# A change to a kernel

A Trainium2 kernel in Tile for eight cores. Each change is traced through the code before it is run; then its result is given, and at the end why.

## The inputs

From the reference program:

~~~python
kernel_name = 'mk_metaformer_d1_conv_nchw512_r4_4e329b'
~~~

The reference program's inputs, by name, type and shape, before any split over the cores:

~~~text
x: bfloat16 [4, 128, 32, 32]
L0_conv_w_scale1: bfloat16 [32, 128, 1, 1]
L0_conv_gn1_g: bfloat16 [32]
L0_conv_gn1_b: bfloat16 [32]
L0_conv_w_cata: bfloat16 [9, 32, 3, 3]
L0_conv_w_catb: bfloat16 [9, 32, 3, 3]
L0_conv_w_catc: bfloat16 [9, 32, 3, 3]
L0_conv_w_catd: bfloat16 [9, 32, 3, 3]
L0_conv_w_scale2: bfloat16 [32, 160, 1, 1]
L0_conv_gn2_g: bfloat16 [32]
L0_conv_gn2_b: bfloat16 [32]
L0_conv_w_scale3: bfloat16 [128, 32, 1, 1]
L0_conv_gn3_g: bfloat16 [128]
L0_conv_gn3_b: bfloat16 [128]
L0_ffn_gate_w: bfloat16 [8, 128]
L0_ffn_w1: bfloat16 [8, 512, 128]
L0_ffn_b1: bfloat16 [8, 512]
L0_ffn_w2: bfloat16 [8, 128, 512]
L0_ffn_b2: bfloat16 [8, 128]
~~~

## The kernel

This version passes the check below.

~~~python
import numpy as np
import ml_dtypes
import concourse.bass as bass
import concourse.tile as tile
from concourse import mybir
from concourse.libnrt import (
    PhysicalAddress,
    get_dma_mask_from_physical,
    logical_to_physical_core_id,
)
BF = mybir.dt.bfloat16
F32 = mybir.dt.float32
AF = mybir.ActivationFunctionType
OP = mybir.AluOpType
AX = mybir.AxisListType
DILS = (1, 4, 8, 12)
GROUPS = [list(range(8))]
def input_shard_spec():
    return {"x": (("core_a", "core_b"), None, None, None)}
def _bf(a):
    return np.ascontiguousarray(a).astype(ml_dtypes.bfloat16)
def _const_a():
    p = np.arange(128)
    return _bf(np.concatenate([np.eye(128), np.eye(128) - 1.0 / 128, np.full((128, 128), 1.0 / 128)], axis=1))
def _const_b():
    p = np.arange(128)
    g1 = (p[:, None] % 32 == p[None, :] % 32) / 1024.0
    g2 = (p[:, None] // 4 == p[None, :] // 4) / 8.0
    g3 = (p[:, None] // 4 == p[None, :] // 4) / 4.0
    segm = np.broadcast_to((np.arange(32) % 8 != 0) * 1.0, (128, 32))
    bm = (p[:, None] % 4 == np.arange(4)[None, :]) * 1.0
    return _bf(np.concatenate([g1, g2, g3, segm, bm], axis=1))
def _const_w():
    ewc = np.zeros((36, 4, 4, 4, 9))
    for d in range(4):
        for k in range(9):
            for b in range(4):
                ewc[9 * d + k, b, d, b, k] = 1.0
    ew2 = np.zeros((36, 4, 32, 4))
    for o in range(32):
        for b in range(4):
            ew2[o, b, o, b] = 1.0
    return _bf(np.concatenate([ewc.reshape(36, 576), ew2.reshape(36, 512)], axis=1))
def _const_m():
    q = np.eye(128).reshape(128, 4, 32)
    z = np.zeros((128, 32))
    return _bf(
        np.stack(
            [
                np.concatenate([q[:, 0], q[:, 1], z, z, q[:, 2], q[:, 3]], axis=1),
                np.concatenate([q[:, 2], q[:, 3], q[:, 0], q[:, 1], z, z], axis=1),
            ]
        )
    )
def _win(t, i, j, d):
    slot = 4 + (i - 1) * (4 if d == 1 else d // 4)
    c = 12 + (j - 1) * d
    return t[:, slot, c : c + 32, :].rearrange("p c r -> p (c r)")
def kernel(tc, ins, outs):
    nc = tc.nc
    with (
        tc.sbuf_pool(name="sb", bufs=1) as sb,
        tc.psum_pool(name="pwt", bufs=1) as pwt,
    ):
        gath = sb.tile([128, 4, 8, 128], BF, name="gath")
        yx = sb.tile([128, 130], F32, name="yx")
        with tc.collective(
            replica_groups=GROUPS, shared_outs=[gath[:], yx[:]], sems=5
        ) as cc:
            with tc.manual_schedule(
                engines={mybir.EngineType.PE, mybir.EngineType.Activation, mybir.EngineType.DVE}
            ):
                _body(tc, nc, ins, outs[0], sb, pwt, gath, yx, cc)
def _arms(tc):
    for arm in tc.SwitchCoreId([mybir.EngineType.Pool]):
        rank = arm.logical % 8
        base = arm.logical - rank
        def route(r):
            phys = logical_to_physical_core_id(base + r, arm.node_id_4)
            pa = PhysicalAddress.from_phys(phys)
            return pa.pnc, pa.rid, get_dma_mask_from_physical(arm.pa.phys, phys)
        def mask_between(r, s):
            a = logical_to_physical_core_id(base + r, arm.node_id_4)
            b = logical_to_physical_core_id(base + s, arm.node_id_4)
            return get_dma_mask_from_physical(a, b)
        yield rank, route, mask_between
def _body(tc, nc, ins, out, sb, pwt, gath, yx, cc):
    V, S, G, T = nc.vector, nc.scalar, nc.gpsimd, nc.tensor
    ca_d = nc.inline_tensor(_const_a(), name="kca")
    cb_d = nc.inline_tensor(_const_b(), name="kcb")
    cw_d = nc.inline_tensor(_const_w(), name="kcw")
    cm_d = nc.inline_tensor(_const_m(), name="kcm")
    x0 = ins["x"][0]
    xw = sb.tile([128, 2, 512], BF, name="xw")
    xo = sb.tile([128, 512], BF, name="xo")
    ca = sb.tile([128, 384], BF, name="ca")
    cb = sb.tile([128, 384 + 36], BF, name="cb")
    cw = sb.tile([36, 1088], BF, name="cw")
    mk = sb.tile([128, 192], BF, name="mk")
    w1c = sb.tile([32, 128], BF, name="w1c")
    wc = sb.tile([36, 288], BF, name="wc")
    w2c = sb.tile([32, 160], BF, name="w2c")
    w3c = sb.tile([128, 32], BF, name="w3c")
    prm = sb.tile([128, 6], BF, name="prm")
    w1s = sb.tile([128, 8, 4, 128], BF, name="w1s")
    w2s = sb.tile([128, 8, 512], BF, name="w2s")
    gw = sb.tile([8, 128], BF, name="gw")
    b2s = sb.tile([8, 128], BF, name="b2s")
    b1s = sb.tile([128, 8, 4], BF, name="b1s")
    xdw = sb.tile([128, 9, 56, 4], BF, name="xdw")
    tb = sb.tile([128, 512], BF, name="tb")
    eps = sb.tile([128, 2], F32, name="eps")
    eps2 = sb.tile([128, 2], F32, name="eps2")
    wz = sb.tile([128, 1], BF, name="wz")
    V.memset(wz[:], 0.0)
    for s in range(2):
        nc.sync.dma_start(
            out=xw[:, s, :].rearrange("p (r c) -> p r c", r=16), in_=x0[:, 16 * s : 16 * s + 16, :]
        )
    S.dma_start(out=ca[:], in_=ca_d[:, :])
    S.dma_start(out=w1c[:], in_=ins["L0_conv_w_scale1"][:, :, 0, 0])
    S.dma_start(out=cb[:], in_=cb_d[:, :])
    S.dma_start(out=cw[:], in_=cw_d[:, :])
    S.preload_act_table_set("natural_log_exp_and_others")
    pid = nc.sync.partition_id()
    half = nc.sync.snap(pid % 2)
    for q, n in enumerate("abcd"):
        nc.sync.dma_start(
            out=wc[9 * q : 9 * q + 9, :],
            in_=ins["L0_conv_w_cat" + n][:, :, :, :].rearrange("k c i j -> k (c i j)"),
        )
    nc.sync.dma_start(out=w2c[:], in_=ins["L0_conv_w_scale2"][:, :, 0, 0])
    nc.sync.dma_start(out=mk[:], in_=cm_d[bass.ds(half, 1), :, :].rearrange("a p i -> (a p) i"))
    for q, n in enumerate(("gn1_g", "gn1_b", "gn2_g", "gn2_b")):
        src = ins["L0_conv_" + n][:]
        G.dma_start(
            out=prm[:, q : q + 1],
            in_=bass.AP(src.tensor, src.offset, [[0, 4], [1, 32], [1, 1]] if q < 2 else [[1, 32], [0, 4], [1, 1]]),
        )
    for q, n in enumerate(("gn3_g", "gn3_b")):
        G.dma_start(out=prm[:, 4 + q : 5 + q], in_=ins["L0_conv_" + n][:].unsqueeze(1))
    for hh in range(2):
        e0 = 4 * hh
        nc.sync.dma_start(
            out=w2s[:, e0 : e0 + 4], in_=ins["L0_ffn_w2"][e0 : e0 + 4].rearrange("e d h -> d e h")
        )
    for hh in range(2):
        e0 = 4 * hh
        nc.sync.dma_start(
            out=w1s[:, e0 : e0 + 4],
            in_=ins["L0_ffn_w1"][e0 : e0 + 4].rearrange("e (p j) d -> p e j d", j=4),
        )
    G.dma_start(out=b1s[:], in_=ins["L0_ffn_b1"][:, :].rearrange("e (p j) -> p e j", j=4))
    G.dma_start(out=gw[:], in_=ins["L0_ffn_gate_w"][:, :])
    G.dma_start(out=w3c[:], in_=ins["L0_conv_w_scale3"][:, :, 0, 0])
    G.dma_start(out=b2s[:], in_=ins["L0_ffn_b2"][:, :])
    nc.sync.dma_start(
        out=xo[:].rearrange("p (r c) -> p r c", r=16), in_=x0[:, bass.ds(half * 16, 16), :]
    )
    V.memset(eps[:, 0:1], 1e-6)
    V.memset(eps[:, 1:2], 1e-5)
    V.memset(eps2[:, 0:1], 0.0)
    V.memset(eps2[:, 1:2], 1e-5)
    V.memset(xdw[:, :, 0:12, :], 0.0)
    V.memset(xdw[:, :, 44:56, :], 0.0)
    V.memset(tb[96:128, :], 1.0)
    ident = ca[:, 0:128]
    center = ca[:, 128:256]
    ones = ca[:, 256:384]
    segm = cb[:, 384:416]
    bm = cb[:, 416:420]
    ewc = cw[:, 0:576].rearrange("p (b n) -> p b n", b=4)
    ew2 = cw[:, 576:1088].rearrange("p (b n) -> p b n", b=4)
    gs = sb.tile([128, 3, 128], F32, name="gs")
    prf = sb.tile([128, 6], F32, name="prf")
    G.tensor_copy(prf[:], prm[:])
    w1m = sb.tile([128, 8, 4, 128], BF, name="w1m")
    gn = sb.tile([8, 128], BF, name="gn")
    w3r = sb.tile([128, 32, 4], BF, name="w3r")
    for e in range(8):
        G.tensor_sub(
            w1m[:, e, :, 0:127], w1s[:, e, :, 0:127], w1s[:, e, :, 127:128].to_broadcast([128, 4, 127])
        )
        G.tensor_copy(w1m[:, e, :, 127:128], b1s[:, e, :].unsqueeze(2))
        if e == 0:
            G.tensor_scalar(gn[:], gw[:, 127:128].to_broadcast([8, 128]), -1.0, 0.0, OP.mult, OP.add)
            G.tensor_copy(w3r[:], w3c[:].unsqueeze(2).to_broadcast([128, 32, 4]))
    w1t = sb.tile([128, 32], BF, name="w1t")
    w1h = sb.tile([128, 32], BF, name="w1h")
    w1l = sb.tile([128, 32], BF, name="w1l")
    wcd = sb.tile([128, 9, 144], BF, name="wcd")
    w2b = sb.tile([128, 5, 128], BF, name="w2b")
    w3t = sb.tile([128, 4, 128], BF, name="w3t")
    gwt = sb.tile([128, 8], BF, name="gwt")
    w1T = sb.tile([128, 8, 4, 128], BF, name="w1T")
    w2T = sb.tile([128, 8, 4, 128], BF, name="w2T")
    todo = [(1, e) for e in range(8)] + [(0, e) for e in range(8)]
    def copy(eng, o, i):
        (V.tensor_copy if eng == "V" else S.copy)(o, i)
    def fill(engs):
        for eng in engs:
            if not todo:
                return
            which, e = todo.pop(0)
            wq = pp.tile([128, 4, 128], BF, name="wq", tag="wt", bufs=2)
            for j in range(4):
                src = w2s[:, e, :].rearrange("p (h j) -> p h j", j=4)[:, :, j] if which else w1m[:, e, j, :]
                T.transpose(wq[:, j, :], src, ident)
            copy(eng, (w2T if which else w1T)[:, e], wq[:])
    def prep_wc(g, eng):
        wq = pp.tile([128, 512], F32, name="wq", tag="wt", bufs=2)
        for u in range(3):
            tap = 3 * g + u
            a = wc[:, tap : tap + 1]
            lt = bass.AP(a.tensor, a.offset, [list(a.ap[0]), [9, 32]])
            for b in range(4):
                T.matmul(
                    wq[32 * b : 32 * b + 32, 144 * u : 144 * u + 144],
                    lhsT=lt,
                    rhs=ewc[0:36, b, :],
                    start=True,
                    stop=True,
                    tile_position=(0, 32 * b),
                )
        copy(eng, wcd[:, 3 * g : 3 * g + 3, :].rearrange("p t n -> p (t n)"), wq[:, 0:432])
    def prep_w2(qs, eng):
        wq = pp.tile([128, 512], F32, name="wq", tag="wt", bufs=2)
        for u, q in enumerate(qs):
            for b in range(4):
                T.matmul(
                    wq[32 * b : 32 * b + 32, 128 * u : 128 * u + 128],
                    lhsT=w2c[:, 32 * q : 32 * q + 32],
                    rhs=ew2[0:32, b, :],
                    start=True,
                    stop=True,
                    tile_position=(0, 32 * b),
                )
        n = len(qs)
        copy(eng, w2b[:, qs[0] : qs[0] + n, :].rearrange("p q n -> p (q n)"), wq[:, 0 : 128 * n])
    def prep_w3(eng):
        wq = pp.tile([128, 512], F32, name="wq", tag="wt", bufs=2)
        T.matmul(
            wq[:, 0:128], lhsT=w3r[:].rearrange("p o b -> p (o b)"), rhs=ident, start=True, stop=True
        )
        T.matmul(wq[:, 128:136], lhsT=gw[:], rhs=ca[0:8, 0:8], start=True, stop=False)
        T.matmul(
            wq[:, 128:136], lhsT=gn[:], rhs=ca[0:8, 0:8], start=False, stop=True
        )
        V.tensor_mul(
            w3t[:],
            wq[:, 0:128].unsqueeze(1).to_broadcast([128, 4, 128]),
            bm.unsqueeze(2).to_broadcast([128, 4, 128]),
        )
        copy(eng, gwt[:], wq[:, 128:136])
    def rms(out, g, b, gp):
        gv = out[:, 3:5]
        V.tensor_add(gv, gp[:], eps2[:])
        V.scalar_tensor_tensor(out[:, 2:3], gv[:, 0:1], gv[:, 0:1], gv[:, 1:2], OP.mult, OP.subtract, reverse1=True)
        S.activation(out[:, 2:3], out[:, 2:3], AF.Ln)
        S.activation(out[:, 2:3], out[:, 2:3], AF.Exp, scale=-0.5)
        V.tensor_mul(out[:, 0:1], out[:, 2:3], g)
        V.scalar_tensor_tensor(out[:, 1:2], gv[:, 0:1], out[:, 0:1], b, OP.mult, OP.subtract, reverse1=True)
    ysb = sb.tile([128, 130], F32, name="ysb")
    x1 = sb.tile([128, 512], F32, name="x1")
    x1b = sb.tile([128, 512], BF, name="x1b")
    with tc.psum_pool(name="pp", bufs=1) as pp:
        def bank(shape, name, dt=F32):
            return pp.tile(shape, dt, name=name, tag="b", bufs=5)
        wp = bank([128, 512], "wp")
        def warm(n):
            for _ in range(n):
                T.matmul(
                    wp[:],
                    lhsT=wz[:].to_broadcast([128, 128]),
                    rhs=wz[:].to_broadcast([128, 512]),
                    start=True,
                    stop=True,
                )
        warm(6)
        xc = [bank([128, 512], "xc%d" % s) for s in range(2)]
        for s in range(2):
            T.matmul(xc[s][:], lhsT=center, rhs=xw[:, s, :], start=True, stop=True)
        p1 = pp.tile([128, 2, 32], F32, name="p1", tag="wt", bufs=2)
        T.matmul(p1[:, 0, :], lhsT=w1c[:], rhs=ca[0:32, 0:32], start=True, stop=True)
        V.tensor_copy(w1t[:], p1[:, 0, :])
        T.matmul(p1[:, 1, :], lhsT=center, rhs=w1t[:], start=True, stop=True)
        V.tensor_copy(w1h[:], p1[:, 1, :])
        V.tensor_sub(w1l[:], p1[:, 1, :], w1h[:])
        V.tensor_copy(gs[:].rearrange("p a c -> p (a c)"), cb[:, 0:384])
        sq = sb.tile([128, 2, 512], BF, name="sq")
        zr = bank([128, 256], "zr")
        var = bank([128, 256], "var")
        S.activation(sq[:, 0, :], xc[0][:], AF.Square)
        S.activation(sq[:, 1, :], xc[1][:], AF.Square)
        for q in range(4):
            for u, w in enumerate((w1h, w1l)):
                T.matmul(
                    zr[32 * q : 32 * q + 32, :],
                    lhsT=w[:],
                    rhs=xw[:, q // 2, 256 * (q % 2) : 256 * (q % 2) + 256],
                    start=u == 0,
                    stop=u == 1,
                    tile_position=(0, 32 * q),
                )
        for q in range(4):
            T.matmul(
                var[32 * q : 32 * q + 32, :],
                lhsT=ones[:, 0:32],
                rhs=sq[:, q // 2, 256 * (q % 2) : 256 * (q % 2) + 256],
                start=True,
                stop=True,
                tile_position=(0, 32 * q),
            )
        rstd = sb.tile([128, 256], F32, name="rstd")
        S.activation(rstd[:], var[:], AF.Ln, bias=eps[:, 0:1])
        S.activation(rstd[:], rstd[:], AF.Exp, scale=-0.5)
        warm(3)
        zs = sb.tile([128, 256], F32, name="zs")
        st1 = sb.tile([128, 2], F32, name="st1")
        ab1 = sb.tile([128, 5], F32, name="ab1")
        V.tensor_tensor_reduce(zs[:], zr[:], rstd[:], 1.0, 0.0, OP.mult, OP.add, accum_out=st1[:, 0:1])
        prep_wc(0, "V")
        prep_wc(1, "V")
        zq = sb.tile([128, 256], F32, name="zq")
        S.activation(zq[:], zs[:], AF.Square, accum_out=st1[:, 1:2])
        gp1 = pwt.tile([128, 2], F32, name="gp1", tag="sm")
        T.matmul(gp1[:], lhsT=gs[:, 0, :], rhs=st1[:], start=True, stop=True)
        prep_wc(2, "S")
        rms(ab1, prf[:, 0:1], prf[:, 1:2], gp1)
        xd = sb.tile([128, 256], BF, name="xd")
        S.activation(xd[:], zs[:], AF.Relu, bias=ab1[:, 1:2], scale=ab1[:, 0:1])
        prep_w2([0, 1, 2], "V")
        prep_w2([3, 4], "V")
        zw = [bank([128, 512], "zw%d" % s) for s in range(2)]
        cuts = []
        for b in range(4):
            i = 0
            while i < 28:
                rho = 4 * b - 12 + i
                if rho < 0:
                    q, r, l = 2 + (16 + rho) // 8, (16 + rho) % 8, mk[:, 64 + 32 * ((16 + rho) // 8) :]
                elif rho < 16:
                    q, r, l = rho // 8, rho % 8, mk[:, 32 * (rho // 8) :]
                else:
                    q, r, l = 2 + (rho - 16) // 8, (rho - 16) % 8, mk[:, 128 + 32 * ((rho - 16) // 8) :]
                n = min(8 - r, 28 - i)
                if i < 16:
                    n = min(n, 16 - i)
                cuts.append((b, i, n, q, r, l))
                i += n
        cuts.sort(key=lambda c: (c[1], c[0]))
        for b, i, n, q, r, l in cuts:
            T.matmul(
                zw[i // 16][32 * b : 32 * b + 32, (i % 16) * 32 : (i % 16 + n) * 32],
                lhsT=l[:, 0:32],
                rhs=xd[:, 32 * r : 32 * (r + n)],
                start=True,
                stop=True,
                tile_position=(0, 32 * b),
            )
        def put(eng, slot, n, src):
            copy(eng, xdw[:, slot : slot + n, 12:44, :], src.rearrange("p (g r c) -> p g c r", g=n, c=32))
        put("S", 3, 2, zw[0][:, 256:512])
        put("V", 5, 1, zw[1][:, 0:128])
        put("S", 0, 1, zw[0][:, 352:480])
        copy("V", xdw[:, 8, 12:44, 0:3], zw[0][:, 416:512].rearrange("p (r c) -> p c r", c=32))
        copy("V", xdw[:, 8, 12:44, 3:4], zw[1][:, 0:32].rearrange("p (r c) -> p c r", c=32))
        put("S", 1, 2, zw[0][:, 0:256])
        put("V", 6, 2, zw[1][:, 128:384])
        lg = bank([128, 4, 36], "lg")
        Y = bank([128, 128], "Y")
        lgv = lg[:].rearrange("p d (b k) -> p (d b) k", b=4)
        mx = sb.tile([128, 16], F32, name="mx")
        ls = sb.tile([128, 16, 9], F32, name="ls")
        ex = sb.tile([128, 16, 9], F32, name="ex")
        sm = sb.tile([128, 16], F32, name="sm")
        rs = sb.tile([128, 16], F32, name="rs")
        E = sb.tile([128, 4, 9, 4], BF, name="E")
        Gs = sb.tile([128, 4, 9, 128], BF, name="Gs")
        P = sb.tile([128, 4, 9, 128], BF, name="P")
        order = [4, 1, 8, 12]
        widx = [1, 0, 2, 3]
        def logits(u):
            d, di = order[u], widx[u]
            for tap in range(9):
                i, j = divmod(tap, 3)
                T.matmul(
                    lg[:, u, :],
                    lhsT=_win(xdw, i, j, d),
                    rhs=wcd[:, tap, 36 * di : 36 * di + 36],
                    start=tap == 0,
                    stop=tap == 8,
                )
        gi = [0]
        def proj(u, i):
            d, di = order[u], widx[u]
            gi[0] += 1
            g = (
                bank([128, 3, 128], "g")
                if gi[0] % 5 in (1, 2, 3)
                else pp.tile([128, 3, 128], F32, name="gw", tag="wt", bufs=2)
            )
            for j in range(3):
                T.matmul(g[:, j, :], lhsT=_win(xdw, i, j, d), rhs=w2b[:, 1 + di, :], start=True, stop=True)
            return g
        def soft1(u0, n):
            r = slice(4 * u0, 4 * (u0 + n))
            V.tensor_reduce(mx[:, r], lgv[:, r], AX.X, OP.max)
            V.tensor_sub(ls[:, r], lgv[:, r], mx[:, r].unsqueeze(2).to_broadcast([128, 4 * n, 9]))
            S.activation(ex[:, r], ls[:, r], AF.Exp)
        def soft2(u0, n):
            r = slice(4 * u0, 4 * (u0 + n))
            V.tensor_reduce(sm[:, r], ex[:, r], AX.X, OP.add)
            V.reciprocal(rs[:, r], sm[:, r])
            V.tensor_mul(
                E[:, u0 : u0 + n].rearrange("p d k b -> p d b k"),
                ex[:, r].rearrange("p (d b) k -> p d b k", b=4),
                rs[:, r].rearrange("p (d b) -> p d b", b=4).unsqueeze(3).to_broadcast([128, n, 4, 9]),
            )
        def prod(u, k0, k1, src):
            V.tensor_mul(
                P[:, u, k0:k1].rearrange("p k (o b) -> p k o b", b=4),
                src.rearrange("p k (o b) -> p k o b", b=4),
                E[:, u, k0:k1].unsqueeze(2).to_broadcast([128, k1 - k0, 32, 4]),
            )
        def accum(u, last=False):
            for k in range(9):
                T.matmul(Y[:], lhsT=P[:, u, k, :], rhs=ident, start=False, stop=last and k == 8)
        def evac(u, i, g):
            S.copy(Gs[:, u, 3 * i : 3 * i + 3, :], g[:])
        logits(0)
        logits(1)
        soft1(0, 2)
        T.matmul(Y[:], lhsT=w2b[:, 0, :], rhs=_win(xdw, 1, 1, 1), start=True, stop=False)
        for i in range(3):
            evac(0, i, proj(0, i))
        logits(2)
        logits(3)
        soft2(0, 2)
        soft1(2, 2)
        prod(0, 0, 9, Gs[:, 0])
        for i in range(3):
            evac(1, i, proj(1, i))
        accum(0)
        soft2(2, 2)
        prod(1, 0, 9, Gs[:, 1])
        for i in range(3):
            evac(2, i, proj(2, i))
        accum(1)
        g = proj(3, 0)
        evac(3, 0, g)
        g1 = proj(3, 1)
        g2 = proj(3, 2)
        prod(2, 0, 9, Gs[:, 2])
        accum(2)
        prod(3, 3, 6, g1[:])
        prod(3, 6, 9, g2[:])
        prod(3, 0, 3, Gs[:, 3, 0:3])
        accum(3, last=True)
        sty = sb.tile([128, 6], F32, name="sty")
        S.copy(ysb[:, 0:128], Y[:])
        V.bn_stats(sty[:], Y[:])
        V.bn_aggr(ysb[:, 128:130], sty[:])
        V.scalar_tensor_tensor(
            ysb[:, 129:130], ysb[:, 128:129], ysb[:, 128:129], ysb[:, 129:130], OP.mult, OP.add
        )
        for rank, route, _ in _arms(tc):
            pnc, rid, mask = route(rank ^ 1)
            cc.remote_dma(
                yx[:], ysb[:], remote_sem=cc.sems[0], pid=pnc, routing_id=rid, dma_engine_mask=mask
            )
            cc.wait_inc(cc.sems[0], bin(mask).count("1"), acquire=[yx[:]])
        prep_w3("V")
        fill("VSVVSVVSVVSVVSVV")
        ab2 = sb.tile([128, 5], F32, name="ab2")
        gp2 = pwt.tile([128, 2], F32, name="gp2", tag="sm")
        T.matmul(gp2[:], lhsT=gs[:, 1, :], rhs=ysb[:, 128:130], start=True, stop=False)
        T.matmul(gp2[:], lhsT=gs[:, 1, :], rhs=yx[:, 128:130], start=False, stop=True)
        rms(ab2, prf[:, 2:3], prf[:, 3:4], gp2)
        y2 = sb.tile([128, 2, 128], BF, name="y2")
        z3 = [bank([128, 512], "z3%d" % s) for s in range(2)]
        st3 = sb.tile([128, 2, 6], F32, name="st3")
        mv3 = sb.tile([128, 2], F32, name="mv3")
        ab3 = sb.tile([128, 5], F32, name="ab3")
        for s in range(2):
            S.activation(
                y2[:, s, :], (ysb if s == 0 else yx)[:, 0:128], AF.Relu, bias=ab2[:, 1:2], scale=ab2[:, 0:1]
            )
            for b in range(4):
                T.matmul(
                    z3[s][:, 128 * b : 128 * b + 128],
                    lhsT=w3t[:, b, :],
                    rhs=y2[:, s, :],
                    start=True,
                    stop=True,
                )
            V.bn_stats(st3[:, s, :], z3[s][:])
        V.bn_aggr(mv3[:], st3[:])
        V.scalar_tensor_tensor(mv3[:, 1:2], mv3[:, 0:1], mv3[:, 0:1], mv3[:, 1:2], OP.mult, OP.add)
        gp3 = pwt.tile([128, 2], F32, name="gp3", tag="sm")
        T.matmul(gp3[:], lhsT=gs[:, 2, :], rhs=mv3[:], start=True, stop=True)
        rms(ab3, prf[:, 4:5], prf[:, 5:6], gp3)
        r3 = sb.tile([128, 512], F32, name="r3")
        xc2 = bank([128, 512], "xc2")
        var2 = bank([128, 512], "var2")
        sq2 = sb.tile([128, 512], BF, name="sq2")
        rstd2 = sb.tile([128, 512], F32, name="rstd2")
        hv = [slice(256 * h, 256 * h + 256) for h in range(2)]
        for h in hv:
            S.activation(
                r3[:, h].rearrange("p (b r c) -> p b c r", b=2, r=4),
                z3[0][:, h].rearrange("p (b c r) -> p b c r", b=2, r=4),
                AF.Relu,
                bias=ab3[:, 1:2],
                scale=ab3[:, 0:1],
            )
            V.tensor_add(x1b[:, h], r3[:, h], xo[:, h])
            T.matmul(xc2[:, h], lhsT=center, rhs=x1b[:, h], start=True, stop=True)
        for h in hv:
            G.tensor_add(x1[:, h], r3[:, h], xo[:, h])
            S.activation(sq2[:, h], xc2[:, h], AF.Square)
            T.matmul(var2[:, h], lhsT=ones, rhs=sq2[:, h], start=True, stop=True)
        for h in hv:
            S.activation(rstd2[:, h], var2[:, h], AF.Ln, bias=eps[:, 1:2])
        for h in hv:
            S.activation(rstd2[:, h], rstd2[:, h], AF.Exp, scale=-0.5)
            V.tensor_mul(tb[0:127, h], xc2[0:127, h], rstd2[0:127, h])
        S.preload_act_table_set("gelu_and_others")
    comb = sb.tile([128, 4, 8], F32, name="comb")
    cT = sb.tile([8, 512], BF, name="cT")
    acc = sb.tile([128, 4, 128], F32, name="acc")
    accb = sb.tile([128, 4, 128], BF, name="accb")
    osb = sb.tile([128, 4, 128], BF, name="osb")
    def router():
        combb = sb.tile([128, 4, 8], BF, name="combb")
        lp = pwt.tile([128, 4, 8], F32, name="lp", tag="sm")
        for t in range(4):
            T.matmul(lp[:, t, :], lhsT=tb[:, 128 * t : 128 * t + 128], rhs=gwt[:], start=True, stop=True)
        lgt = sb.tile([128, 4, 8], F32, name="lgt")
        V.tensor_copy(lgt[:], lp[:])
        m8 = sb.tile([128, 4, 8], F32, name="m8")
        for t in range(4):
            V.max(m8[:, t, :], lgt[:, t, :])
        m2 = m8[:, :, 1:2].to_broadcast([128, 4, 8])
        gt = sb.tile([128, 4, 8], F32, name="gt")
        eq = sb.tile([128, 4, 8], F32, name="eq")
        cn = sb.tile([128, 4, 8], F32, name="cn")
        c0 = sb.tile([128, 4], F32, name="c0")
        mm = sb.tile([128, 4], F32, name="mm")
        dl = sb.tile([128, 4, 8], F32, name="dl")
        th = sb.tile([128, 4, 8], F32, name="th")
        V.tensor_add(mm[:], m8[:, :, 0], m8[:, :, 1])
        V.scalar_tensor_tensor(
            dl[:], lgt[:], 2.0, mm[:].unsqueeze(2).to_broadcast([128, 4, 8]), OP.mult, OP.subtract
        )
        S.activation(th[:], dl[:], AF.Tanh, scale=0.5)
        V.tensor_tensor(gt[:], lgt[:], m2, OP.is_gt)
        V.tensor_tensor(eq[:], lgt[:], m2, OP.is_equal)
        V.tensor_tensor_scan(
            cn[:].rearrange("p t e -> p (t e)"), segm, eq[:].rearrange("p t e -> p (t e)"), 0.0, OP.mult, OP.add
        )
        V.tensor_reduce(c0[:], gt[:], AX.X, OP.add)
        V.tensor_add(cn[:], cn[:], c0[:].unsqueeze(2).to_broadcast([128, 4, 8]))
        V.scalar_tensor_tensor(cn[:], cn[:], 2.0, eq[:], OP.is_le, OP.mult)
        V.tensor_add(gt[:], gt[:], cn[:])
        V.tensor_scalar(th[:], th[:], 0.5, 0.5, OP.mult, OP.add)
        V.tensor_mul(comb[:], th[:], gt[:])
        G.tensor_copy(combb[:], comb[:])
        return combb
    def comb_t(combb):
        ct = pwt.tile([8, 512], BF, name="ct", tag="sm")
        for t in range(4):
            T.transpose(ct[:, 128 * t : 128 * t + 128], combb[:, t, :], ident)
        V.tensor_copy(cT[:], ct[:])
    with tc.psum_pool(name="p3", bufs=1) as p3, tc.sbuf_pool(name="sbh", bufs=3) as sbh:
        steps = [(t, p) for t in range(4) for p in range(4)]
        hs, gss = {}, {}
        def mm1(n):
            t, p = steps[n]
            h = p3.tile([128, 8, 128], F32, name="h", tag="h", bufs=2)
            for u in range(8):
                T.matmul(
                    h[:, u, :],
                    lhsT=w1T[:, 2 * p + u // 4, u % 4, :],
                    rhs=tb[:, 128 * t : 128 * t + 128],
                    start=True,
                    stop=True,
                )
            hs[n] = h
        def act(n):
            hg = sbh.tile([128, 8, 128], BF, name="hg")
            S.activation(hg[:], hs.pop(n)[:], AF.Gelu)
            gss[n] = hg
        def mm2(n):
            t, p = steps[n]
            hg = gss.pop(n)
            y = p3.tile([128, 2, 128], F32, name="y", tag="y", bufs=2)
            for u in range(8):
                T.matmul(
                    y[:, u // 4, :],
                    lhsT=hg[:, u, :],
                    rhs=w2T[:, 2 * p + u // 4, u % 4, :],
                    start=u % 4 == 0,
                    stop=u % 4 == 3,
                )
            for v in range(2):
                e = 2 * p + v
                if e == 0:
                    V.tensor_scalar_mul(acc[:, t, :], y[:, v, :], comb[:, t, e : e + 1])
                else:
                    V.scalar_tensor_tensor(
                        (accb if e == 7 else acc)[:, t, :],
                        y[:, v, :],
                        comb[:, t, e : e + 1],
                        acc[:, t, :],
                        OP.mult,
                        OP.add,
                    )
        def finish(t):
            o = p3.tile([128, 128], F32, name="o", tag="o")
            T.matmul(o[:], lhsT=b2s[:], rhs=cT[:, 128 * t : 128 * t + 128], start=True, stop=False)
            T.matmul(o[:], lhsT=accb[:, t, :], rhs=ident, start=False, stop=True)
            V.tensor_add(osb[:, t, :], o[:], x1[:, 128 * t : 128 * t + 128])
            V.tensor_add(gath[:, t, 0, :], o[:], x1[:, 128 * t : 128 * t + 128])
            for rank, route, mask_between in _arms(tc):
                if rank == 0:
                    total = sum(bin(mask_between(r, 0)).count("1") for r in range(1, 8))
                    cc.wait_inc(cc.sems[1 + t], total, acquire=[gath[:, t]])
                else:
                    pnc, rid, mask = route(0)
                    cc.remote_dma(
                        gath[:, t, rank, :],
                        osb[:, t, :],
                        remote_sem=cc.sems[1 + t],
                        pid=pnc,
                        routing_id=rid,
                        dma_engine_mask=mask,
                    )
            for g in range(4):
                nc.sync.dma_start(
                    out=out[g, :, :, :]
                    .rearrange("c (h t r) w -> t c h (r w)", h=2, t=4)[t],
                    in_=gath[:, t, 2 * g : 2 * g + 2, :],
                    cond=pid == 0,
                )
        mm1(0)
        combb = router()
        act(0)
        mm1(1)
        for n in range(16):
            if n + 1 < 16:
                act(n + 1)
            mm2(n)
            if n == 0:
                comb_t(combb)
            if n + 2 < 16:
                mm1(n + 2)
            if n % 4 == 0 and n:
                finish(n // 4 - 1)
        finish(3)
~~~

## The check

Each version is built for the chip and then run in the instruction-level simulator with its race detector on. The run must end, and the outputs must be finite and agree with the reference within bounds. A version can fail by a data race, a semaphore race, a deadlock, NaN or inf, wrong values, a read of memory that it has not written, or a refusal by the build. The simulator fills memory that was never written with NaN and refuses most reads of bytes that still belong to an earlier tile. Tile gives a tile its slot at its first write; tiles of one tag take their slots in the order in which the code first writes them, while other ready work may be reordered; a deadlock over slots is found when the kernel is built. The race detector takes semaphore waits and drains, with what follows from them, as order. Queue order serves between TensorE's matmuls and transposes, except in the row-tile case below; on another engine it does not order a compute instruction's write after an earlier compute instruction's read, whatever the distance. It also counts as data races, when nothing orders them, two engines on one PSUM bank and 32-partition quadrant, reads included; two matmuls from different row tiles of one tiling mode into one bank and quadrant; and two Pool instructions in which different Q7 cores both read or both write the same 16 partitions, the cores being counted from each operand's start partition. A wait on an engine's compute instruction covers its earlier compute instructions. Most reads of SBUF or PSUM bytes last written under another tensor's name are refused, padding included.

## Change 1, to the kernel above

~~~diff
--- before.py
+++ after.py
@@ -117,11 +117,11 @@
         nc.sync.dma_start(
             out=xw[:, s, :].rearrange("p (r c) -> p r c", r=16), in_=x0[:, 16 * s : 16 * s + 16, :]
         )
+    S.preload_act_table_set("natural_log_exp_and_others")
     S.dma_start(out=ca[:], in_=ca_d[:, :])
     S.dma_start(out=w1c[:], in_=ins["L0_conv_w_scale1"][:, :, 0, 0])
     S.dma_start(out=cb[:], in_=cb_d[:, :])
     S.dma_start(out=cw[:], in_=cw_d[:, :])
-    S.preload_act_table_set("natural_log_exp_and_others")
     pid = nc.sync.partition_id()
     half = nc.sync.snap(pid % 2)
     for q, n in enumerate("abcd"):
@@ -142,13 +142,13 @@
     for hh in range(2):
         e0 = 4 * hh
         nc.sync.dma_start(
-            out=w2s[:, e0 : e0 + 4], in_=ins["L0_ffn_w2"][e0 : e0 + 4].rearrange("e d h -> d e h")
+            out=w1s[:, e0 : e0 + 4],
+            in_=ins["L0_ffn_w1"][e0 : e0 + 4].rearrange("e (p j) d -> p e j d", j=4),
         )
     for hh in range(2):
         e0 = 4 * hh
         nc.sync.dma_start(
-            out=w1s[:, e0 : e0 + 4],
-            in_=ins["L0_ffn_w1"][e0 : e0 + 4].rearrange("e (p j) d -> p e j d", j=4),
+            out=w2s[:, e0 : e0 + 4], in_=ins["L0_ffn_w2"][e0 : e0 + 4].rearrange("e d h -> d e h")
         )
     G.dma_start(out=b1s[:], in_=ins["L0_ffn_b1"][:, :].rearrange("e (p j) -> p e j", j=4))
     G.dma_start(out=gw[:], in_=ins["L0_ffn_gate_w"][:, :])
@@ -194,15 +194,18 @@
     gwt = sb.tile([128, 8], BF, name="gwt")
     w1T = sb.tile([128, 8, 4, 128], BF, name="w1T")
     w2T = sb.tile([128, 8, 4, 128], BF, name="w2T")
-    todo = [(1, e) for e in range(8)] + [(0, e) for e in range(8)]
+    todo = [(w, e) for e in range(8) for w in (0, 1)]
     def copy(eng, o, i):
         (V.tensor_copy if eng == "V" else S.copy)(o, i)
-    def fill(engs):
-        for eng in engs:
+    def fill(engs, tags="w"):
+        for n, eng in enumerate(engs):
             if not todo:
                 return
             which, e = todo.pop(0)
-            wq = pp.tile([128, 4, 128], BF, name="wq", tag="wt", bufs=2)
+            if tags[n % len(tags)] == "w":
+                wq = pp.tile([128, 4, 128], BF, name="wq", tag="wt", bufs=2)
+            else:
+                wq = pp.tile([128, 4, 128], BF, name="wqb", tag="b", bufs=5)
             for j in range(4):
                 src = w2s[:, e, :].rearrange("p (h j) -> p h j", j=4)[:, :, j] if which else w1m[:, e, j, :]
                 T.transpose(wq[:, j, :], src, ident)
@@ -252,14 +255,17 @@
             bm.unsqueeze(2).to_broadcast([128, 4, 128]),
         )
         copy(eng, gwt[:], wq[:, 128:136])
-    def rms(out, g, b, gp):
+    def rms(out, g, b, gp, meanwhile=None):
         gv = out[:, 3:5]
         V.tensor_add(gv, gp[:], eps2[:])
         V.scalar_tensor_tensor(out[:, 2:3], gv[:, 0:1], gv[:, 0:1], gv[:, 1:2], OP.mult, OP.subtract, reverse1=True)
         S.activation(out[:, 2:3], out[:, 2:3], AF.Ln)
         S.activation(out[:, 2:3], out[:, 2:3], AF.Exp, scale=-0.5)
+        V.tensor_mul(gv[:, 1:2], gv[:, 0:1], g)
+        if meanwhile:
+            meanwhile()
         V.tensor_mul(out[:, 0:1], out[:, 2:3], g)
-        V.scalar_tensor_tensor(out[:, 1:2], gv[:, 0:1], out[:, 0:1], b, OP.mult, OP.subtract, reverse1=True)
+        V.scalar_tensor_tensor(out[:, 1:2], gv[:, 1:2], out[:, 2:3], b, OP.mult, OP.subtract, reverse1=True)
     ysb = sb.tile([128, 130], F32, name="ysb")
     x1 = sb.tile([128, 512], F32, name="x1")
     x1b = sb.tile([128, 512], BF, name="x1b")
@@ -267,22 +273,23 @@
         def bank(shape, name, dt=F32):
             return pp.tile(shape, dt, name=name, tag="b", bufs=5)
         wp = bank([128, 512], "wp")
-        def warm(n):
+        def warm(n, wp, cols=512):
             for _ in range(n):
                 T.matmul(
-                    wp[:],
+                    wp[:, 0:cols],
                     lhsT=wz[:].to_broadcast([128, 128]),
-                    rhs=wz[:].to_broadcast([128, 512]),
+                    rhs=wz[:].to_broadcast([128, cols]),
                     start=True,
                     stop=True,
                 )
-        warm(6)
+        warm(5, wp)
         xc = [bank([128, 512], "xc%d" % s) for s in range(2)]
         for s in range(2):
             T.matmul(xc[s][:], lhsT=center, rhs=xw[:, s, :], start=True, stop=True)
         p1 = pp.tile([128, 2, 32], F32, name="p1", tag="wt", bufs=2)
         T.matmul(p1[:, 0, :], lhsT=w1c[:], rhs=ca[0:32, 0:32], start=True, stop=True)
         V.tensor_copy(w1t[:], p1[:, 0, :])
+        warm(2, wp, 256)
         T.matmul(p1[:, 1, :], lhsT=center, rhs=w1t[:], start=True, stop=True)
         V.tensor_copy(w1h[:], p1[:, 1, :])
         V.tensor_sub(w1l[:], p1[:, 1, :], w1h[:])
@@ -292,6 +299,18 @@
         var = bank([128, 256], "var")
         S.activation(sq[:, 0, :], xc[0][:], AF.Square)
         S.activation(sq[:, 1, :], xc[1][:], AF.Square)
+        def var_mm(qs):
+            for q in qs:
+                T.matmul(
+                    var[32 * q : 32 * q + 32, :],
+                    lhsT=ones[:, 0:32],
+                    rhs=sq[:, q // 2, 256 * (q % 2) : 256 * (q % 2) + 256],
+                    start=True,
+                    stop=True,
+                    tile_position=(0, 32 * q),
+                )
+        var_mm((0, 1))
+        var_mm((2, 3))
         for q in range(4):
             for u, w in enumerate((w1h, w1l)):
                 T.matmul(
@@ -302,35 +321,27 @@
                     stop=u == 1,
                     tile_position=(0, 32 * q),
                 )
-        for q in range(4):
-            T.matmul(
-                var[32 * q : 32 * q + 32, :],
-                lhsT=ones[:, 0:32],
-                rhs=sq[:, q // 2, 256 * (q % 2) : 256 * (q % 2) + 256],
-                start=True,
-                stop=True,
-                tile_position=(0, 32 * q),
-            )
         rstd = sb.tile([128, 256], F32, name="rstd")
         S.activation(rstd[:], var[:], AF.Ln, bias=eps[:, 0:1])
         S.activation(rstd[:], rstd[:], AF.Exp, scale=-0.5)
-        warm(3)
+        prep_wc(0, "V")
+        prep_wc(1, "V")
         zs = sb.tile([128, 256], F32, name="zs")
         st1 = sb.tile([128, 2], F32, name="st1")
         ab1 = sb.tile([128, 5], F32, name="ab1")
         V.tensor_tensor_reduce(zs[:], zr[:], rstd[:], 1.0, 0.0, OP.mult, OP.add, accum_out=st1[:, 0:1])
-        prep_wc(0, "V")
-        prep_wc(1, "V")
         zq = sb.tile([128, 256], F32, name="zq")
         S.activation(zq[:], zs[:], AF.Square, accum_out=st1[:, 1:2])
         gp1 = pwt.tile([128, 2], F32, name="gp1", tag="sm")
         T.matmul(gp1[:], lhsT=gs[:, 0, :], rhs=st1[:], start=True, stop=True)
         prep_wc(2, "S")
+        warm(3, wp)
         rms(ab1, prf[:, 0:1], prf[:, 1:2], gp1)
         xd = sb.tile([128, 256], BF, name="xd")
         S.activation(xd[:], zs[:], AF.Relu, bias=ab1[:, 1:2], scale=ab1[:, 0:1])
         prep_w2([0, 1, 2], "V")
         prep_w2([3, 4], "V")
+        warm(4, wp, 128)
         zw = [bank([128, 512], "zw%d" % s) for s in range(2)]
         cuts = []
         for b in range(4):
@@ -429,10 +440,12 @@
         def evac(u, i, g):
             S.copy(Gs[:, u, 3 * i : 3 * i + 3, :], g[:])
         logits(0)
+        g00 = proj(0, 0)
         logits(1)
         soft1(0, 2)
         T.matmul(Y[:], lhsT=w2b[:, 0, :], rhs=_win(xdw, 1, 1, 1), start=True, stop=False)
-        for i in range(3):
+        evac(0, 0, g00)
+        for i in (1, 2):
             evac(0, i, proj(0, i))
         logits(2)
         logits(3)
@@ -471,12 +484,12 @@
             )
             cc.wait_inc(cc.sems[0], bin(mask).count("1"), acquire=[yx[:]])
         prep_w3("V")
-        fill("VSVVSVVSVVSVVSVV")
+        fill("SVSVSVV", "wbbwbwb")
         ab2 = sb.tile([128, 5], F32, name="ab2")
         gp2 = pwt.tile([128, 2], F32, name="gp2", tag="sm")
         T.matmul(gp2[:], lhsT=gs[:, 1, :], rhs=ysb[:, 128:130], start=True, stop=False)
         T.matmul(gp2[:], lhsT=gs[:, 1, :], rhs=yx[:, 128:130], start=False, stop=True)
-        rms(ab2, prf[:, 2:3], prf[:, 3:4], gp2)
+        rms(ab2, prf[:, 2:3], prf[:, 3:4], gp2, lambda: fill("V"))
         y2 = sb.tile([128, 2, 128], BF, name="y2")
         z3 = [bank([128, 512], "z3%d" % s) for s in range(2)]
         st3 = sb.tile([128, 2, 6], F32, name="st3")
@@ -494,18 +507,25 @@
                     start=True,
                     stop=True,
                 )
+            fill("VV", "bw") if s == 0 else fill("SSSS", "wwbb")
             V.bn_stats(st3[:, s, :], z3[s][:])
         V.bn_aggr(mv3[:], st3[:])
         V.scalar_tensor_tensor(mv3[:, 1:2], mv3[:, 0:1], mv3[:, 0:1], mv3[:, 1:2], OP.mult, OP.add)
         gp3 = pwt.tile([128, 2], F32, name="gp3", tag="sm")
         T.matmul(gp3[:], lhsT=gs[:, 2, :], rhs=mv3[:], start=True, stop=True)
-        rms(ab3, prf[:, 4:5], prf[:, 5:6], gp3)
+        rms(ab3, prf[:, 4:5], prf[:, 5:6], gp3, lambda: fill("V"))
+        fill("V")
         r3 = sb.tile([128, 512], F32, name="r3")
         xc2 = bank([128, 512], "xc2")
-        var2 = bank([128, 512], "var2")
+        rb = bank([128, 512], "rb")
+        wp2 = pp.tile([128, 512], F32, name="wp2", tag="wt", bufs=2)
+        var2 = pwt.tile([128, 4], F32, name="var2", tag="sm")
         sq2 = sb.tile([128, 512], BF, name="sq2")
-        rstd2 = sb.tile([128, 512], F32, name="rstd2")
+        xcs = sb.tile([128, 512], F32, name="xcs")
+        ln2 = sb.tile([128, 4], F32, name="ln2")
+        rstd2 = sb.tile([128, 4], BF, name="rstd2")
         hv = [slice(256 * h, 256 * h + 256) for h in range(2)]
+        warm(8, wp2, 128)
         for h in hv:
             S.activation(
                 r3[:, h].rearrange("p (b r c) -> p b c r", b=2, r=4),
@@ -516,15 +536,29 @@
             )
             V.tensor_add(x1b[:, h], r3[:, h], xo[:, h])
             T.matmul(xc2[:, h], lhsT=center, rhs=x1b[:, h], start=True, stop=True)
-        for h in hv:
+            warm(2, wp2, 128)
+        for i, h in enumerate(hv):
             G.tensor_add(x1[:, h], r3[:, h], xo[:, h])
             S.activation(sq2[:, h], xc2[:, h], AF.Square)
-            T.matmul(var2[:, h], lhsT=ones, rhs=sq2[:, h], start=True, stop=True)
+            V.tensor_copy(xcs[:, h], xc2[:, h])
+            for t in (2 * i, 2 * i + 1):
+                T.matmul(
+                    var2[:, t : t + 1], lhsT=sq2[:, 128 * t : 128 * t + 128], rhs=ones[:, 0:1], start=True, stop=True
+                )
+        S.activation(ln2[:], var2[:], AF.Ln, bias=eps[:, 1:2])
+        S.activation(rstd2[:], ln2[:], AF.Exp, scale=-0.5)
+        warm(6, wp2, 128)
+        for t in range(4):
+            T.matmul(
+                rb[:, 128 * t : 128 * t + 128],
+                lhsT=rstd2[:, t : t + 1].to_broadcast([128, 128]),
+                rhs=ident,
+                start=True,
+                stop=True,
+            )
+        warm(6, wp2, 128)
         for h in hv:
-            S.activation(rstd2[:, h], var2[:, h], AF.Ln, bias=eps[:, 1:2])
-        for h in hv:
-            S.activation(rstd2[:, h], rstd2[:, h], AF.Exp, scale=-0.5)
-            V.tensor_mul(tb[0:127, h], xc2[0:127, h], rstd2[0:127, h])
+            V.tensor_mul(tb[0:127, h], rb[0:127, h], xcs[0:127, h])
         S.preload_act_table_set("gelu_and_others")
     comb = sb.tile([128, 4, 8], F32, name="comb")
     cT = sb.tile([8, 512], BF, name="cT")
@@ -572,6 +606,7 @@
         for t in range(4):
             T.transpose(ct[:, 128 * t : 128 * t + 128], combb[:, t, :], ident)
         V.tensor_copy(cT[:], ct[:])
+    assert not todo
     with tc.psum_pool(name="p3", bufs=1) as p3, tc.sbuf_pool(name="sbh", bufs=3) as sbh:
         steps = [(t, p) for t in range(4) for p in range(4)]
         hs, gss = {}, {}
@@ -636,16 +671,15 @@
                         routing_id=rid,
                         dma_engine_mask=mask,
                     )
-            for g in range(4):
+            for h in range(2):
                 nc.sync.dma_start(
-                    out=out[g, :, :, :]
-                    .rearrange("c (h t r) w -> t c h (r w)", h=2, t=4)[t],
-                    in_=gath[:, t, 2 * g : 2 * g + 2, :],
+                    out=out.rearrange("g c (h t r) w -> h t c g (r w)", h=2, t=4)[h, t],
+                    in_=gath[:, t].rearrange("c (g h) n -> h c g n", h=2)[h],
                     cond=pid == 0,
                 )
         mm1(0)
+        act(0)
         combb = router()
-        act(0)
         mm1(1)
         for n in range(16):
             if n + 1 < 16:
~~~

### Trace

1. Hunks in diff order.
 - ACT table preload moves ahead of the four `S.dma_start` calls.
 - The `w1s` loads now precede the `w2s` loads.
 - `todo` interleaves `(0,e)`, `(1,e)`. `fill` gains `tags`, with "b" or "wt" PSUM slots.
 - `rms` gains `V.tensor_mul(gv[:, 1:2], ...)`, `meanwhile`, and a new shift formula.
 - `warm` takes a tile and a width, and is called later on `wp`.
 - `var` matmuls go before `zr`. `prep_wc(0/1)` go before the reduce.
 - `g00` is projected before `logits(1)`.
 - Seven fills precede `gp2`. Nine more are spread over `rms`, the `z3` loop and a last `fill("V")`.
 - The LayerNorm tail uses `var2` [128,4] on tag "sm", `rb`, `wp2`, `xcs`, `ln2`, and bf16 `rstd2`.
 - `assert not todo` is added. Output goes by two DMAs per `t`, and `act(0)` precedes `router()`.

2. Preload and load order. Nothing in the preload touches SBUF tiles. `w1s` is still read by Pool for `w1m`, and `w2s` by the transposes. Both are written under their own names by tracked DMAs.

3. Fill count. There are 16 entries. "SVSVSVV" takes 7. `rms(ab2)` takes 1 (8). s=0 takes "VV" (10) and s=1 takes "SSSS" (14). `rms(ab3)` takes 1 (15), and the last `fill("V")` takes 1 (16). `assert not todo` holds. Entries run (0,0),(1,0),(0,1),...,(1,7), and `which` picks `w2s` for 1 and `w1m` for 0. All `w1T` and `w2T` slices are written before `mm1(0)`. "wbbwbwb" has 7 characters, matching its engines.

4. Could waiting for `w1m` before `gp2` deadlock the exchange? Pool makes `w1m` and also runs the arms with `wait_inc` on `sems[0]`. If Pool placed a `w1m` piece after the wait, PE would stall until the peer's `ysb` arrived. The peer's `ysb` needs only `Y`, `S.copy`, `bn_stats`, `bn_aggr` and the `scalar_tensor_tensor` after it, all ahead of its fills on PE, ACT and DVE. No cycle exists in either direction.

5. Tag "b", five slots. First writes are `wp`, `xc0`, `xc1`, then `var`, then `zr`: at most five live. `wp` is last touched by `warm(4, wp, 128)`, ahead of the `zw0` first write in PE order, so its slot can be freed. `xc0` and `xc1` end at the Squares, and `var` and `zr` at Ln and the reduce. Next come `zw0`, `zw1`, `lg`, `g00`, `Y`: five again. The `zw` tiles end at the `put` copies, which all stand earlier in the code. Then proj(0,1) and proj(0,2) (gi 2, 3) take the two `zw` slots with `lg`, `Y`, `g00` live: exactly five.
 Does `evac(0,0,g00)` wait on something later? On ACT it follows `ex = Exp`, which waits on DVE, which waits on `logits(0)` and `logits(1)`. PE issues those before proj(0,1). No loop.
 A middle use: gi=6 takes a bank freed by an evac of u=0. The last, gi=11 and 12, come with `Y` live and `lg` done after soft1(2,2).

6. Later "b" tiles. Fill tiles b die at their own copy. After `Y` is read, at most the four "b" tiles of the first seven fills are live, and from `z30` on at most `z30`, `z31` and one or two fill tiles. Then `z30`, `xc2`, `rb` are live. This never exceeds five. Tag "wt": `p1`, wc0, wc1 (`p1` already read by `w1h`/`w1l`), wc2, w2, w2, then four `gw` tiles, `prep_w3`'s `wq` and the "w" fill tiles. At the tail `wp2` takes one slot with no later contender. The banks are 5+2 plus 1 for "sm": eight.

7. Does an engine wait on itself through `meanwhile`? DVE order is add, subtract, mul into `gv[:,1]`, copy of the fill tile, then `out[:,0]`. The copy needs transposes PE queued after `gp2`, whose operands are already made. In the `z3` loop the s=1 ACT copies need PE work after z31, which needs `y2[:,1]`, made earlier on ACT. This runs forward.

8. `rms` values. Old shift: b − m·(rstd·g). New: `gv[:,1]` = m·g, then (m·g)·rstd taken from b by `reverse1`. It is the same up to rounding. The second moment in `gv[:,1:2]` is overwritten: is it still needed? Its only reader is the earlier variance instruction. That is a write after a read on DVE, which queue order does not cover, so a wait is required. Inside the context all accesses are to tile `out`, and the framework records WAR dependencies and supplies semaphores, under manual ordering as well. ACT touches only column 2 while this writes column 4. Closed.

9. Early PE reorder. `var` matmuls use `sq`; both Squares are written before them. Each `zr` quadrant runs u=0 start, u=1 stop, with column tiles on disjoint quadrants, so per the Trainium skill on PSUM no first_mm clears another group. DVE copies wc0 and wc1 before the reduce, while the `gp1` matmul sits later on PE. `warm` writes only `wp`'s own bank and nobody reads it.

10. LayerNorm numbers. `lhsT=sq2[:,128t:...]`, `rhs=ones[:,0:1]` (1/128) gives out[token] = mean of squares. Each t writes one column, and its start flag clears bits, not data, with no open group in the bank. `ln2` = Ln(var+1e-5), and `rstd2` = exp(−0.5 ln) in bf16. For `rb`, out[m,n] = Σk rstd2[k,t]·I[k,n] = rstd2[n,t]: the token scale on every partition. Both operands are bf16, and a zero-step stationary operand has the same form as `wz`. `tb = rb·xcs` has one PSUM input and one SBUF input, which DVE permits. Row 127 keeps 1.0 from the memset.

11. Does bf16 rstd move the router? The error is up to about 0.2–0.4 % and common to a token. `gwt` is gw_d − gw_127 with no bias row, so a common scale keeps the order of logits. Re-rounding of `tb` can shift near ties, but it did so before at the same size. The tanh weights move little.

12. `xc2` is read by both ACT (Square) and DVE (`xcs` copy), one bank and all quadrants. Is it a collision? This is one tensor, and the framework serialises a same-bank pair of engines within a tensor. PE's second half of `xc2` is held the same way. `var2` on "sm" follows `gp3`, read by DVE in `rms`. `lp` follows `var2`, read by ACT Ln. Both readers precede in code.

13. `act(0)` before `router()`. ACT runs Gelu on h0, then Tanh. PE has `mm1(0)` then `lp`. Neither waits on the other's later work. `hg` has three buffers.

14. Output. `h t c g (r w)` at [h,t] gives [128,4,128] with row 16h+4t+r. Source `c (g h) n -> h c g n` at [h] gives offset 128h, partition 128, g step 256, n 128. Rank = 2g+h matches the old slice `2g:2g+2`. After indexing, the partition is dim 0 again, as the Trainium skill on SBUF demands. The two DMAs cover ranks h, h+2, h+4, h+6, so all eight. `wait_inc` acquires `gath[:, t]`, and the `V.tensor_add` to rank 0 is tracked. Increments per `sems[1+t]` are unchanged.

15. Space: `xcs` adds 2 KiB and `rstd2` sheds nearly as much. Growth is negligible.

16. No fault remains. The riskiest new access is the DVE overwrite of `gv[:,1:2]`, closed by the tracked dependency on `out`. Next is the fivefold "b" occupancy around `g00`, closed by the `put` copies ending both `zw` tiles first. The forecast is a pass, with small residual risk in bf16 rstd near router ties.

Verdict before the run: it passes the check (chance of passing: 84 in 100).

### Result

The version passed the check.

## Why change 1 passed

A near version read memory that it had not written, or went out of bounds:

~~~text
concourse.bass_interp.WorkerFailure: Worker process crashed during simulation: 1 (exit code 1), 2 (exit code 1), 3 (exit code 1), 4 (exit code 1), 5 (exit code 1), 6 (exit code 1), 7 (exit code 1), 8 (exit code 1)
Worker 1 raised RuntimeError: Attempt to read data for sbuf tensor w1T_197 (id: 41) accessed memory that's uninitialized
(The other workers' errors are in this exception's `raised`, and on stderr.)
~~~

From that version to this one:

~~~diff
--- before.py
+++ after.py
@@ -508,5 +508,5 @@
                     stop=True,
                 )
-            fill("V", "b") if s == 0 else fill("SSS", "wwb")
+            fill("VV", "bw") if s == 0 else fill("SSSS", "wwbb")
             V.bn_stats(st3[:, s, :], z3[s][:])
         V.bn_aggr(mv3[:], st3[:])
@@ -607,4 +607,5 @@
             T.transpose(ct[:, 128 * t : 128 * t + 128], combb[:, t, :], ident)
         V.tensor_copy(cT[:], ct[:])
+    assert not todo
     with tc.psum_pool(name="p3", bufs=1) as p3, tc.sbuf_pool(name="sbh", bufs=3) as sbh:
         steps = [(t, p) for t in range(4) for p in range(4)]
~~~

The change spreads the weight transposes over many places, and the easiest break is a slice of `w1T` or `w2T` that is never filled. The rule comes from the check and the message: bytes must be written before they are read.

`todo = [(w, e) for e in range(8) for w in (0, 1)]` holds 16 entries, and each `fill` character pops one:
- `fill("SVSVSVV", "wbbwbwb")`: 7
- `lambda: fill("V")` in the second `rms`: 1
- `fill("VV", "bw")` at s = 0: 2
- `fill("SSSS", "wwbb")` at s = 1: 4
- `lambda: fill("V")` in the third `rms`: 1
- the last `fill("V")`: 1

The total is 16, all before `mm1(0)`.

The near version had `fill("V", "b")` and `fill("SSS", "wwb")` there, 1 + 3 instead of 2 + 4, so 14 pops. The entries left over are (0, 7) and (1, 7), which are `w1T[:, 7]` and `w2T[:, 7]`. The first read of slice 7 is in `mm1(3)`, where p = 3 and `2 * p + u // 4` reaches 7. The message names `w1T_197` as uninitialized, which fits; it gives no slice, so `mm1(3)` is the likely reader.

Here `assert not todo` turns such a miscount into a build failure. It writes nothing itself.

On a chip. No chip run of this version is shown, and a pass in the simulator leaves that open.

The trace in hindsight. The forecast was right. Step 3 decided it: 7, 8, 10, 14, 15, 16 recounts correctly, and the near version's 14 shows the danger. Step 16 ranks the `gv[:,1:2]` overwrite and the "b" occupancy as riskiest and leaves out the fill count.

Step 4 is false in supposing that with a `w1m` piece after the wait "PE would stall until the peer's `ysb` arrived". By default `cc.wait_inc` executes nothing and does not hold Pool; later accesses of `yx` wait. Its conclusion, no cycle, stands.

The pass settles for the simulator the slot doubts of steps 5 and 6, the write after a read of step 8, the bank sharing of step 12 and the accuracy doubt of step 11 on these inputs. Steps 8 and 12 rested on the framework's dependency tracking.

To carry over. When one batch of queued fills is split over several calls, count the items popped by every call, loop trip and callback against the list before the first reader, and assert that the list is empty.
